# A change to a kernel

A Trainium2 kernel in raw Bass. Each change is traced through the code before it is run; then its result is given, and at the end why.

## The inputs

From the reference program:

~~~python
kernel_name = 'mk_recurrent_d2_jaxref_r8_8d0fa4'
~~~

The reference program's inputs, by name, type and shape:

~~~text
L0_attn_x: float32 [16, 256, 128]
L0_attn_Wq: float32 [128, 128]
L0_attn_Wk: float32 [128, 128]
L0_attn_Wv: float32 [128, 128]
L0_attn_Wf1: float32 [128, 16]
L0_attn_Wf2: float32 [16, 128]
L0_attn_Wbeta: float32 [128, 8]
L0_attn_Wog1: float32 [128, 16]
L0_attn_Wog2: float32 [16, 128]
L0_attn_norm_w: float32 [128]
L0_attn_Wo: float32 [128, 128]
L0_ffn_gate_w: float32 [64, 128]
L0_ffn_gate_bias: float32 [64]
L0_ffn_We_gate: float32 [64, 128, 64]
L0_ffn_We_up: float32 [64, 128, 64]
L0_ffn_We_down: float32 [64, 64, 128]
L0_ffn_Ws_gate: float32 [128, 64]
L0_ffn_Ws_up: float32 [128, 64]
L0_ffn_Ws_down: float32 [64, 128]
L1_attn_wq: float32 [128, 32]
L1_attn_bq: float32 [32]
L1_attn_wqc: float32 [32, 0]
L1_attn_bqc: float32 [0]
L1_attn_wqr: float32 [128, 128]
L1_attn_bqr: float32 [128]
L1_attn_wkv: float32 [128, 32]
L1_attn_bkv: float32 [32]
L1_attn_wkr: float32 [128, 128]
L1_attn_bkr: float32 [128]
L1_attn_wkc: float32 [32, 0]
L1_attn_bkc: float32 [0]
L1_attn_wv: float32 [32, 128]
L1_attn_bv: float32 [128]
L1_attn_wo: float32 [128, 128]
L1_attn_bo: float32 [128]
L1_ffn_gate: float32 [128, 16]
L1_ffn_W1: float32 [16, 128, 256]
L1_ffn_b1: float32 [16, 256]
L1_ffn_W2: float32 [16, 256, 128]
L1_ffn_b2: float32 [16, 128]
~~~

## The kernel

This version passes the check below. Parts that the changes do not touch are left out, as marked.

~~~python
from contextlib import ExitStack
import numpy as np
import concourse.bass as bass
from concourse import mybir
F32 = mybir.dt.float32
F32R = mybir.dt.float32r
BF16 = mybir.dt.bfloat16
ALU = mybir.AluOpType
ACT = mybir.ActivationFunctionType
AX = mybir.AxisListType
P = 128
B, N, D = 16, 256, 128
TP = 32
NT = N // TP
TOK = B * TP
NS = TOK // P
BS = P // TP
# ... lines 18 to 33 left out
H1, HD1, DC1 = 16, 8, 32
# ... lines 35 to 37 left out
        self.base, self.per_tile, self.n = tile * per_tile, per_tile, 0
# ... lines 39 to 43 left out
def layer0(nc, d, scratch, sem):
    z_dram, y_dram, g_dram = scratch
    with ExitStack() as ctx:
        def sb(name, shape, dt=F32):
            return ctx.enter_context(nc.sbuf_tensor(name, shape, dt))
        ident = sb("ident", [P, P])
# ... lines 50 to 69 left out
        xt_hi, xt_lo = ([sb(f"xt_{part}{i}", [P, TOK], F32R) for i in range(2)] for part in ("hi", "lo"))
# ... lines 71 to 85 left out
        RING = 3
# ... lines 87 to 102 left out
        pb = ctx.enter_context(nc.psum_tensor("pb", [P, 5, 512], F32))
        pbf = pb[:, :, :].rearrange("p a b -> p (a b)")
# ... lines 105 to 163 left out
        CH = 16
# ... lines 165 to 167 left out
        def _(sp):
            xr = d["L0_attn_x"].rearrange("(s b) (t n) d -> t b n s d", b=BS, n=TP)
            def load_x(t):
                for b in range(BS):
                    src = xr[bass.ds(t, 1), b].rearrange("o n s d -> (o n) s d")
# ... lines 173 to 187 left out
            def load_chunk(k):
# ... lines 189 to 191 left out
                dst = stages[k % 3]
                if w < 2:
                    src = d[names[w]][c * CH:(c + 1) * CH].rearrange("e i f -> i e f")
# ... lines 195 to 238 left out
        def _(pool):
            pool.memset(eps[:, 0:1], LN_EPS).then_inc(s_eps, 1)
            pool.memset(eps[:, 1:2], RNN_EPS).then_inc(s_eps, 1)
            for k, (w, c) in enumerate(chunks):
# ... lines 243 to 245 left out
                for m, (hi, lo, at, n, off) in enumerate(parts):
                    src = stages[k % 3][:, off:off + n]
# ... lines 248 to 266 left out
        def _(act):
# ... lines 268 to 304 left out
            def tile(t, par, ahead):
# ... lines 306 to 309 left out
                for r in range(SLOTS):
# ... lines 311 to 321 left out
                    dst = (act_g, act_u, act_c)[what][0:n, p % RING, :]
# ... lines 323 to 433 left out
        def _(dve):
            def over(ap, n):
                return ap.unsqueeze(len(ap.shape)).to_broadcast([*ap.shape, n])
# ... lines 437 to 447 left out
            def layer_norm(t, par, stage):
# ... lines 449 to 458 left out
                elif stage == 2:
# ... lines 460 to 462 left out
                    dve.tensor_tensor(xn[:, :, :], xc[:, :, :], over(stat[:, 4, :], D), ALU.mult).then_inc(s_xn, 1)
                else:
                    dve.wait_ge(s_xth, t + 1)
                    dve.tensor_tensor(xt_lo[par][:, :], pb[:, 0, :], xt_hi[par][:, :].bitcast(F32), ALU.subtract).then_inc(s_xtl, 1)
            def route(t):
                c = Count(t, ROUTE)
                dve.wait_ge(s_sc, t + 1)
                dve.tensor_tensor(biased[:, :, :], scores[:, :, :], bias64[:, :].unsqueeze(1).to_broadcast([P, NS, E0]), ALU.add).then_inc(s_rt, 1)
# ... lines 471 to 485 left out
                dve.tensor_tensor(eq, eq, tri[:, :].unsqueeze(1).to_broadcast([P, NS, G0 * G0]), ALU.mult).then_inc(s_rt, 1)
# ... lines 487 to 489 left out
                dve.tensor_reduce(penalty[:, :, :], cmp_gt[:, :, :, :], AX.X, ALU.add).then_inc(s_rt, 1)
                dve.wait_ge(s_rt, c.next())
                dve.tensor_scalar(penalty[:, :, :], penalty[:, :, :], float(TG0), NEG, ALU.is_ge, ALU.mult).then_inc(s_rt, 1)
                dve.wait_ge(s_rt, c.next())
                m4 = masked[:, :, :].rearrange("p s (g e) -> p s g e", g=G0)
                dve.tensor_tensor(m4, biased[:, :, :].rearrange("p s (g e) -> p s g e", g=G0), over(penalty[:, :, :], EG0), ALU.add).then_inc(s_rt, 1)
# ... lines 496 to 508 left out
                dve.tensor_reduce(cw_sum[:, :], cw[:, :, :], AX.X, ALU.add).then_inc(s_rt, 1)
# ... lines 510 to 516 left out
                dve.tensor_tensor(cw[:, :, :], cw[:, :, :], over(cw_sum[:, :], E0), ALU.mult).then_inc(s_rt, 1)
# ... lines 518 to 520 left out
                dve.tensor_tensor(cws[:, :, E0:2 * E0], cw[:, :, :], cws[:, :, 0:E0].bitcast(F32), ALU.subtract).then_inc(s_cws, 1)
# ... lines 522 to 525 left out
            def prepare_norm(t, par):
# ... lines 527 to 530 left out
                dve.tensor_reduce(knorm, prod[:, :, :], AX.X, ALU.add).then_inc(s_kk, 1)
                dve.wait_ge(s_sig, t + 1)
                dve.tensor_scalar(neg_beta, zr[par][:, :, ZB], -2.0, None, ALU.mult).then_inc(s_pr, 1)
            def prepare(t, par):
# ... lines 535 to 541 left out
                dve.tensor_tensor(k, k, over(knorm, HD0), ALU.mult).then_inc(s_pr, 1)
# ... lines 543 to 545 left out
                dve.tensor_tensor(am, prod[:, :, :], over(neg_beta, HD0), ALU.mult).then_inc(s_pr, 1)
                dve.wait_ge(s_pr, c.next())
                for out, a, b in ((along_k, am, k), (q_am, am, q), (q_k, k, q)):
                    dve.tensor_tensor(prod[:, :, :], a, b, ALU.mult).then_inc(s_pr, 1)
                    dve.wait_ge(s_pr, c.next())
                    dve.tensor_reduce(out, prod[:, :, :], AX.X, ALU.add).then_inc(s_pr, 1)
# ... lines 552 to 555 left out
                dve.tensor_tensor(g, k, over(along_k, HD0), ALU.mult).then_inc(s_pr, 1)
                dve.tensor_tensor(prod[:, :, :], k, over(q_am, HD0), ALU.mult).then_inc(s_pr, 1)
# ... lines 558 to 561 left out
                dve.tensor_tensor(prod[:, :, :], g, over(q_k, HD0), ALU.mult).then_inc(s_pr, 1)
# ... lines 563 to 568 left out
            def step(t, par, n):
# ... lines 570 to 578 left out
                dve.tensor_reduce(rs[:, 3, 0:2], products[:, 2:4], AX.X, ALU.add).then_inc(s_st, 1)
                dve.wait_ge(s_st, at + 2)
                dve.tensor_reduce(w3[:, n, :], products[:, 1], AX.X, ALU.add).then_inc(s_st, 1)
                dve.wait_ge(s_st, at + 3)
                dve.tensor_tensor(r, r, z[:, n, VAL:VAL + HD0], ALU.add).then_inc(s_st, 1)
                dve.tensor_tensor(x1, row(ZA), over(w1, HD0), ALU.mult).then_inc(s_st, 1)
                dve.wait_ge(s_st, at + 5)
                dve.tensor_tensor(x2, row(ZK), over(r, HD0), ALU.mult).then_inc(s_st, 1)
# ... lines 587 to 590 left out
            def finish(t, par):
                c = Count(t, POST)
                dve.wait_ge(s_st, (t + 1) * (STEPS * TP))
                dve.tensor_tensor(prod[:, :, :], field(par, VAL), over(q_k, HD0), ALU.mult).then_inc(s_po, 1)
# ... lines 595 to 602 left out
                dve.tensor_reduce(ynorm, prod[:, :, :], AX.X, ALU.add).then_inc(s_yy, 1)
            def finish_norm(t):
# ... lines 605 to 607 left out
                dve.tensor_tensor(yo[:, :, :], yo[:, :, :], over(ynorm, HD0), ALU.mult).then_inc(s_yo, 1)
# ... lines 609 to 632 left out
def layer1(nc, d, scratch, out_dram, sem):
    y_dram, g_dram, x2_dram, g1_dram = scratch
    with ExitStack() as ctx:
        def sb(name, shape, dt=F32):
            return ctx.enter_context(nc.sbuf_tensor("l1_" + name, shape, dt))
        NB = B + 1
        ident = sb("ident", [P, P])
        ident_b, mask_b = sb("ident_b", [P, P], BF16), sb("mask_b", [P, P], BF16)
        rot = sb("rot", [P, P])
        rows = sb("rows", [2 * E1 + 4, P])
# ... lines 643 to 648 left out
        wqk = sb("wqk", [P, 2, 4, D], F32R)
# ... lines 650 to 660 left out
        big0 = sb("big0", [P, E1 * F1], F32R)
        big1 = sb("big1", [P, E1 * F1], F32R)
# ... lines 663 to 665 left out
        qh, ql = sb("qh", [P, B, N], F32R), sb("ql", [P, B, N], F32R)
        kh, kl = sb("kh", [P, B, N], F32R), sb("kl", [P, B, N], F32R)
# ... lines 668 to 675 left out
        xt = [sb(f"xt{i}", [P, 2, TOK], F32R) for i in range(2)]
# ... lines 677 to 681 left out
        row1 = sb("row1", [P, 2, NS])
        gtok = [sb(f"gtok{i}", [P, NS, E1]) for i in range(2)]
        gT = sb("gT", [P, TOK])
# ... lines 685 to 700 stand in the diff
            n = int(np.prod(list(sizes.values())))
            place += n
            assert place <= E1 * F1
            return big2[:, place - n:place].rearrange(pattern, **sizes)
# ... lines 705 to 715 stand in the diff
        outb = ys[:, 2:4, :]
        pb = ctx.enter_context(nc.psum_tensor("l1_pb", [P, 8, 512], F32))
        pbf = pb[:, :, :].rearrange("p a b -> p (a b)")
# ... lines 719 to 722 left out
        s_init = sem("m_constants_set")
# ... lines 724 to 759 left out
        s_rep_ld = sem("a_selectors_loaded")
        s_rep = sem("a_selectors_ready")
# ... lines 762 to 764 left out
        s_ua = sem("a_unit_in_psum")
        s_ua_act = sem("a_unit_read_by_act")
        s_ua_dve = sem("a_unit_read_by_dve")
        s_mc = sem("a_max_chain")
# ... lines 769 to 775 stand in the diff
        s_tb = sem("a_raw_out_transposed")
        s_ot = sem("a_out_ready")
        s_oT_ps, s_oT = sem("a_outT_in_psum"), sem("a_outT_ready")
        s_wo = sem("a_wo_in_psum")
        s_fin = sem("a_final_chain")
        s_done = sem("a_out_final")
# ... lines 782 to 797 stand in the diff
            return s_ua_dve, b * N_DVE + (i + 1 - sum(BY_ACT[:i + 1]))
        block = ctx.enter_context(nc.Block())
        @block.sync
        def _(sp):
            def w(dst, src):
                sp.dma_start(dst, src).then_inc(s_w, 16)
# ... lines 804 to 810 stand in the diff
                for b in range(BS):
                    sp.dma_start(xs[TP * b:TP * (b + 1), :, :], xr[bass.ds(t, 1), b].rearrange("o n s d -> (o n) s d")).then_inc(s_x, 16)
                for s in range(NS):
                    for b in range(BS):
                        src = y_dram[bass.ds(t, 1), (s * BS + b) * H0:(s * BS + b + 1) * H0]
                        sp.dma_start(ys[TP * b:TP * (b + 1), s, :].rearrange("p (h c) -> p h c", h=H0),
                                     src.rearrange("o h n c -> (o n) h c")).then_inc(s_yld, 16)
                sp.dma_start(gs[:, :, :], g_dram[bass.ds(t, 1)].rearrange("o s p c -> (o p) s c")).then_inc(s_gld, 16)
            load(0)
            sp.wait_ge(s_init, 9)
            w(rows[0:2 * E1, :], d["L1_ffn_b1"].rearrange("e (a p) -> (e a) p", a=2))
# ... lines 822 to 842 left out
            def store_tile(dst, src, t, signal):
                r = dst.rearrange("(s b) (t n) d -> t b n s d", b=BS, n=TP)
                for b in range(BS):
                    sp.dma_start(r[bass.ds(t, 1), b].rearrange("o n s d -> (o n) s d"), src[TP * b:TP * (b + 1)]).then_inc(signal, 16)
# ... lines 847 to 857 left out
            with sp.Fori(0, NT - 2) as t:
                pass_x2(t + 1, True)
                store_gate(t)
# ... lines 861 to 870 stand in the diff
            def load_b(b, par):
                view = lambda dram: dram[bass.ds(b, 1)].rearrange("o (k n) d -> n (o k) d", k=2)
                sp.dma_start(x2b[par], view(x2_dram)).then_inc(s_x2l[par], 16)
# ... lines 874 to 886 left out
            sp.wait_ge(s_ost, B * 16)
        @block.gpsimd
        def _(pool):
            zeroed = rows[:, :], wkv[:, :], b2[:, :], wv[:, :], bo[:, :], ones[:, :], gT[:, :]
            for i, (buffer, value) in enumerate((*((z, 0.0) for z in zeroed), (eps[:, 0:1], LN_EPS), (ones[0:1, :], 1.0))):
                if i:
                    pool.wait_ge(s_init, i)
                pool.memset(buffer, value).then_inc(s_init, 1)
            pool.wait_ge(s_init, 9)
            pool.wait_ge(s_w1s, 4)
            pool.memset(ckvT[DC1:DC1 + 1, :, :], 1.0).then_inc(s_init, 1)
            pool.wait_ge(s_init, 10)
            with pool.Fori(0, NT) as t:
                at = bass.ds(t * TP, TP)
                for j, (hi, lo) in enumerate(((qh, ql), (kh, kl))):
                    pool.wait_ge(s_qkh, t * 2 + (j + 1))
                    pool.tensor_tensor(lo[:, :, at], rope[:, 2 * j, :].rearrange("p (b n) -> p b n", n=TP), hi[:, :, at].bitcast(F32), ALU.subtract).then_inc(s_qkl, 1)
            pool.wait_ge(s_w2o, NT * E1)
            pool.memset(ckv_b, 0.0).then_inc(s_init, 1)
            for i in range(2):
                pool.wait_ge(s_init, 11 + 2 * i)
# ... lines 908 to 913 stand in the diff
            act.wait_ge(s_cols_ps, 1)
            act.activation(cols[:, :], pb[:, 0, 0:2 * E1 + 4], ACT.Copy).then_inc(s_cols, 1)
            act.wait_ge(s_cols_ps, 2)
            act.activation(rcols[:, :], pb[:, 1, 0:2], ACT.Copy).then_inc(s_cols, 1)
            act.wait_ge(s_cols, 2)
            act.wait_ge(s_init, 9)
            def front(t, par, stage):
                if stage == "yT":
                    act.wait_ge(s_yt_ps, t + 1)
                    act.activation(yT[:, :], pb[:, 0, :], ACT.Copy, scale=cols[:, 2 * E1 + 2:2 * E1 + 3]).then_inc(s_yt, 1)
                elif stage == "square":
                    act.wait_ge(s_xc, t + 1)
                    act.activation(xn[:, :, :], xc[:, :, :], ACT.Square).then_inc(s_sq, 1)
                elif stage == "sqrt":
                    act.wait_ge(s_var, t + 1)
                    act.activation(stat[:, 3, :], stat[:, 2, :], ACT.Sqrt, bias=eps[:, 0:1], scale=1.0 / D).then_inc(s_std, 1)
                elif stage == "xT":
                    act.wait_ge(s_xt_ps, t + 1)
                    act.activation(xt[par][:, 0, :], pb[:, 0, :], ACT.Copy).then_inc(s_xth, 1)
                elif stage == "exp":
                    act.wait_ge(s_cen, t + 1)
                    act.activation(raw[:, :, :], logits[:, :, :], ACT.Exp).then_inc(s_exp, 1)
            def tile(t, par, ahead):
# ... lines 937 to 942 left out
                act.activation(gT[0:E1, :], pb[0:E1, 1, :], ACT.Copy).then_inc(s_gT, 1)
                act.wait_ge(s_b2, t + 1)
                act.wait_ge(s_g1st, t * (16 * BS))
                act.activation(acc[:, :, :], pb[:, 7, :].rearrange("p (s c) -> p s c", s=NS), ACT.Copy).then_inc(s_acc0, 1)
                for r in range(2 * E1):
# ... lines 948 to 951 left out
                    if r in (6, 8):
                        j = r // 2 - 3
                        act.wait_ge(s_gelu, t * 2 + (j + 1))
                        act.activation((qh, kh)[j][:, :, at], rope[:, 2 * j, :].rearrange("p (b n) -> p b n", n=TP), ACT.Copy).then_inc(s_qkh, 1)
# ... lines 956 to 963 left out
            for stage in ("yT", "square", "sqrt", "xT", "exp"):
                front(0, 0, stage)
            with act.Fori(0, NT // 2 - 1) as i:
# ... lines 967 to 970 left out
            def a_unit(b, par, i):
                if i == 0:
# ... lines 973 to 1000 stand in the diff
                    act.activation(oT[:, :], pb[:, 6, 0:N], ACT.Copy).then_inc(s_oT, 1)
            def both(ba, bx, bo, pa, px, po):
                for i in range(NU):
                    if bo is not None:
# ... lines 1005 to 1016 stand in the diff
                both(i * 2 + 2, i * 2 + 1, i * 2, 0, 1, 0)
                both(i * 2 + 3, i * 2 + 2, i * 2 + 1, 1, 0, 1)
            both(None, B - 1, B - 2, None, 1, 0)
            both(None, None, B - 1, None, None, 1)
        @block.tensor
        def _(pe):
            def mm(out, l, r, start=True, stop=True):
                return pe.matmul(out, l, r, start=start, stop=stop, skip_group_check=True)
            def split3(out, l_hi, l_lo, r_hi, r_lo):
                mm(out, l_hi, r_hi, stop=False)
                mm(out, l_hi, r_lo, start=False, stop=False)
                return mm(out, l_lo, r_hi, start=False)
            pe.wait_ge(s_w, NW * 16)
            pe.transpose(pb[:, 0, 0:2 * E1 + 4], rows[:, :], ident[0:2 * E1 + 4, 0:2 * E1 + 4]).then_inc(s_cols_ps, 1)
            pe.wait_ge(s_cols, 1)
            mm(pb[:, 1, 0:2], rot[:, :], cols[:, 2 * E1:2 * E1 + 2]).then_inc(s_cols_ps, 1)
# ... lines 1033 to 1035 left out
            def front(t, par, stage):
                hi, lo = xt[par][:, 0, :], xt[par][:, 1, :]
# ... lines 1038 to 1054 left out
                else:
# ... lines 1056 to 1059 left out
                    split3(pb[:, 0, :], wkv_hi[:, :], wkv_lo[:, :], hi, lo).then_inc(s_kv_ps, 1)
            def tile(t, par, ahead):
                hi, lo = xt[par][:, 0, :], xt[par][:, 1, :]
                pe.wait_ge(s_acc, t * (NS * E1))
                for j in range(4):
                    split3(pb[:, 2 + j, :], wqk_hi[:, j, :], wqk_lo[:, j, :], hi, lo).then_inc(s_qk_ps, 1)
# ... lines 1066 to 1071 left out
                for e in range(E1 + 1):
                    if ahead and e in PE_AT:
                        front(t + 1, 1 - par, PE_AT[e])
                    if e < E1:
                        for a in range(2):
# ... lines 1077 to 1084 left out
                            split3(pb[:, 2 + r % 3, :], w1_hi[:, at], w1_lo[:, at], hi, lo).then_inc(s_w1o, 1)
# ... lines 1086 to 1090 left out
                    if e > 0:
# ... lines 1092 to 1095 left out
                        for s in range(NS):
                            for a in range(2):
                                last = mm(pb[:, 5 + x % 2, sub[s]], hid[:, (2 * x + a) % HR, sub[s]], w2[:, x, a, :],
                                          start=(a == 0), stop=(a == 1))
                        last.then_inc(s_w2o, 1)
            for stage in PE_AT.values():
                front(0, 0, stage)
            with pe.Fori(0, NT // 2 - 1) as i:
                tile(i * 2, 0, True)
# ... lines 1105 to 1120 stand in the diff
                elif u == "v":
# ... lines 1122 to 1168 stand in the diff
                if i == O_TB:
                    pe.wait_ge(s_raw, b + 1)
                    for g in range(4):
                        for k in range(2):
                            src = o_raw[:, g // 2, N * (g % 2) + P * k:N * (g % 2) + P * (k + 1)]
                            last = pe.transpose(pb[:, 6 + k, P * g:P * (g + 1)], src, ident[:, :])
                    last.then_inc(s_tb, 1)
                if i == O_OT:
                    pe.wait_ge(s_ot, b + 1)
                    for k in range(2):
                        last = pe.transpose(pb[:, 6, P * k:P * (k + 1)], o_tok[:, k, :], ident[:, :])
                    last.then_inc(s_oT_ps, 1)
                if i == O_WO:
                    pe.wait_ge(s_oT, b + 1)
                    for k in range(2):
                        out = pb[:, 7, D * k:D * (k + 1)]
                        mm(out, oT[:, P * k:P * (k + 1)], wo[:, :], stop=False)
                        last = mm(out, ones[:, :], bo[:, :], start=False)
# ... lines 1187 to 1203 stand in the diff
            with pe.Fori(0, B // 2 - 1) as i:
                both(i * 2 + 2, i * 2 + 1, i * 2, 0, 1, 0)
                both(i * 2 + 3, i * 2 + 2, i * 2 + 1, 1, 0, 1)
            both(None, B - 1, B - 2, None, 1, 0)
            both(None, None, B - 1, None, None, 1)
        @block.vector
        def _(dve):
            def over(ap, n):
                return ap.unsqueeze(len(ap.shape)).to_broadcast([*ap.shape, n])
            half = D // 2
            dve.wait_ge(s_w, NW * 16)
            dve.wait_ge(s_init, 9)
            for j in range(2):
                w, hi = wproj[:, j, :], wqk_hi[:, 2 * j, :]
                dve.tensor_copy(hi, w).then_inc(s_prep, 1)
# ... lines 1219 to 1221 left out
                whole = hi.bitcast(F32)
                dve.tensor_tensor(wqk_lo[:, 2 * j, :], w, whole, ALU.subtract).then_inc(s_prep, 1)
                dve.tensor_tensor(wqk_lo[:, 2 * j + 1, 0:half], whole[:, half:D], w[:, half:D], ALU.subtract).then_inc(s_prep, 1)
                dve.tensor_tensor(wqk_lo[:, 2 * j + 1, half:D], w[:, 0:half], whole[:, 0:half], ALU.subtract).then_inc(s_prep, 1)
            dve.tensor_copy(wkv_hi[:, :], wkv[:, :]).then_inc(s_prep, 1)
            dve.tensor_copy(gate_hi[:, :], gate[:, :]).then_inc(s_prep, 1)
            dve.tensor_copy(ident_b[:, :], ident[:, :]).then_inc(s_prep, 1)
            dve.tensor_copy(mask_b[:, :], rope[:, 1, 0:P]).then_inc(s_prep, 1)
# ... lines 1230 to 1236 stand in the diff
                if stage == 0:
                    dve.wait_ge(s_gld, t * 16 + 16)
                    dve.wait_ge(s_x, (t + 1) * (16 * BS))
# ... lines 1240 to 1244 left out
                    dve.tensor_reduce(stat[:, 0, :], xs[:, :, :], AX.X, ALU.add).then_inc(s_ln, 1)
# ... lines 1246 to 1248 left out
                    dve.tensor_tensor(xc[:, :, :], xs[:, :, :], over(stat[:, 1, :], D), ALU.add).then_inc(s_xc, 1)
                elif stage == 1:
                    dve.wait_ge(s_sq, t + 1)
                    dve.tensor_reduce(stat[:, 2, :], xn[:, :, :], AX.X, ALU.add).then_inc(s_var, 1)
                elif stage == 2:
# ... lines 1254 to 1256 left out
                    dve.tensor_tensor(xn[:, :, :], xc[:, :, :], over(stat[:, 4, :], D), ALU.mult).then_inc(s_xn, 1)
                else:
                    dve.wait_ge(s_xth, t + 1)
                    dve.tensor_tensor(xt[par][:, 1, :], pb[:, 0, :], xt[par][:, 0, :].bitcast(F32), ALU.subtract).then_inc(s_xtl, 1)
            def turn(t):
                dve.wait_ge(s_qkl, t * 2)
                at = bass.ds(t * TP, TP)
                for j in range(2):
                    for m, (bias, table) in enumerate(((cols[:, 2 * E1 + j:2 * E1 + j + 1], cosT), (rcols[:, j:j + 1], sinT))):
# ... lines 1266 to 1268 left out
                        dst = rope[:, (2 * j, 1)[m], :].rearrange("p (b n) -> p b n", n=TP)
# ... lines 1270 to 1275 left out
            def centre(t):
                lg = pb[:, 1, 0:NS * E1].rearrange("p (s e) -> p s e", s=NS)
                dve.wait_ge(s_lg, t + 1)
                dve.tensor_reduce(peak, lg, AX.X, ALU.max).then_inc(s_peak, 1)
                dve.wait_ge(s_peak, t + 1)
                dve.tensor_tensor(logits[:, :, :], lg, over(peak, E1), ALU.subtract).then_inc(s_cen, 1)
            def route(t, par):
                c = Count(t, ROUTE)
                dve.wait_ge(s_exp, t + 1)
                dve.tensor_reduce(total, raw[:, :, :], AX.X, ALU.add).then_inc(s_rt, 1)
# ... lines 1286 to 1288 left out
                dve.tensor_tensor(raw[:, :, :], raw[:, :, :], over(total, E1), ALU.mult).then_inc(s_rt, 1)
# ... lines 1290 to 1305 left out
                dve.tensor_reduce(total, raw[:, :, :], AX.X, ALU.add).then_inc(s_rt, 1)
                dve.wait_ge(s_rt, c.next())
                dve.tensor_scalar(total, total, 1e-12, None, ALU.max).then_inc(s_rt, 1)
                dve.wait_ge(s_rt, c.next())
                dve.reciprocal(total, total).then_inc(s_rt, 1)
                dve.wait_ge(s_rt, c.next())
# ... lines 1312 to 1320 stand in the diff
                for e in range(E1):
                    if ahead and e in MIX_AT:
                        mix(t + 1, 1 - par, MIX_AT.index(e))
                    if ahead and e == CENTRE_AT:
                        centre(t + 1)
                    if not ahead and e in SELECT_AT:
                        selectors(SELECT_AT.index(e))
                    dve.wait_ge(s_w2o, t * E1 + (e + 1))
                    for s in range(NS):
                        sub = slice(P * s, P * (s + 1))
# ... lines 1331 to 1343 left out
            for i, ready in enumerate((s_w1, s_w1b)):
                dve.wait_ge(ready, 16)
                n = E1 * F1 // 2
                src = ckvT[:, i * (E1 // 2):(i + 1) * (E1 // 2), :].rearrange("p e f -> p (e f)")
                at = slice(n * i, n * (i + 1))
                dve.tensor_copy(w1_hi[:, at], src).then_inc(s_w1s, 1)
                dve.wait_ge(s_w1s, 2 * i + 1)
                dve.tensor_tensor(w1_lo[:, at], src, w1_hi[:, at].bitcast(F32), ALU.subtract).then_inc(s_w1s, 1)
            with dve.Fori(0, NT // 2 - 1) as i:
                tile(i * 2, 0, True)
                tile(i * 2 + 1, 1, True)
            tile(NT - 2, 0, True)
            tile(NT - 1, 1, False)
# ... lines 1357 to 1378 stand in the diff
                    dve.wait_ge(s_tb, b + 1)
                    dve.reciprocal(rec[:, :, :], raw_o[:, :, :, HD1]).then_inc(s_rec, 1)
                    dve.wait_ge(s_rec, b + 1)
                    o = o_tok.rearrange("p k (h c) -> p k h c", h=H1)
                    for k in range(2):
                        last = dve.tensor_tensor(o[:, k], raw_o[:, k, :, 0:HD1], over(rec[:, k, :], HD1), ALU.mult)
                    last.then_inc(s_ot, 1)
                if i == O_END:
                    dve.wait_ge(s_wo, b + 1)
                    dve.wait_ge(s_g1l[par], n * 16 + 16)
                    dve.tensor_tensor(prodb, pb[:, 7, 0:N].rearrange("p (k c) -> p k c", k=2), g1b[par], ALU.mult).then_inc(s_fin, 1)
# ... lines 1390 to 1406 left out
def build(nc, d, out):
# ... lines 1408 to 1412 left out
    x2 = scratch("x2_scratch", B, N, D)
    g1 = scratch("g1_scratch", B, N, D)
    with ExitStack() as ctx:
        def sem(name):
            return ctx.enter_context(nc.semaphore(name))
        layer0(nc, d, (z, y, g0), sem)
        layer1(nc, d, (y, g0, x2, g1), out, sem)
def constants():
    f = np.float32
    c = {
        "c_ident": np.eye(P, dtype=f),
# ... lines 1424 to 1430 stand in the diff
    angle = np.arange(N, dtype=f)[:, None] * freq[None, :]
    angle = np.concatenate([angle, angle], -1)
    c["c_cosT"] = np.ascontiguousarray(np.cos(angle).T)
    c["c_sinT"] = np.ascontiguousarray(np.sin(angle).T)
    rep = np.zeros((P, 4, 4, P), f)
    for kind, parts in enumerate(((0, 1), (2,), (0, 2), (1,))):
        for h in range(H1):
            for part in parts:
# ... lines 1439 to 1448 stand in the diff
    import concourse.bacc as _bacc
    from concourse.bass_utils import run_bass_kernel_spmd as _run
    nc = _bacc.Bacc("TRN2", target_bir_lowering=False, num_devices=1)
    arrays, d = {}, {}
    for name, a in {**inputs, **constants()}.items():
        if name in UNUSED:
            continue
        a = np.ascontiguousarray(a)
        arrays[f"in_{name}_dram"] = a
        d[name] = nc.dram_tensor(f"in_{name}_dram", a.shape, mybir.dt.from_np(a.dtype), kind="ExternalInput").ap()
    out = nc.dram_tensor("out_0_dram", (B, N, D), F32, kind="ExternalOutput").ap()
# ... lines 1460 to 1462 left out
~~~

## The check

Each version is built for the chip and then run in the instruction-level simulator with its race detector on. The run must end, and the outputs must be finite and agree with the reference within bounds. A version can fail by a data race, a semaphore race, a deadlock, NaN or inf, wrong values, a read of memory that it has not written, or a refusal by the build. The simulator fills memory that was never written with NaN and refuses most reads of bytes that still belong to an earlier tile.

## Change 1, to the kernel above

~~~diff
--- before.py
+++ after.py
@@ -685,16 +685,18 @@
         HR = 4
         hid = sb("hid", [P, HR, TOK])
         acc = sb("acc", [P, NS, D])
-        qb = [b[:, :].rearrange("p (h n) -> p h n", h=H1) for b in (big0, big1)]
-        kr = xt[0][:, :, :].rearrange("p a n -> p (a n)"), wqk[:, :, :, :].rearrange("p a j n -> p (a j n)")
+        GN = 4 * N
+        kr = [big0[:, GN * i:GN * (i + 1)] for i in range(2)]
+        qr = [big0[:, GN * (2 + i):GN * (3 + i)] for i in range(2)]
+        mT = [big1[:, GN * i:GN * (i + 1)] for i in range(2)]
         rep = sb("rep", [P, 4, 4, P], F32R)
         STAGED = 2 * TOK
         rep_stage = rope[:, 0:2, :].rearrange("p a b -> p (a b)")
-        esel = sb("esel", [P, H1, P], F32R)
-        qmask = sb("qmask", [P, 4])
+        minus = sb("minus", [P, P], F32R)
+        pt2 = sb("pt2", [P, 2, 6 * N])
+        turnstile = sb("turnstile", [P, 1])
         mrow = sb("mrow", [P, 2, H1])
-        mhl = sb("mhl", [P, 2, P], F32R)
-        mT = [sb(f"mT{i}", [P, N], F32R) for i in range(2)]
+        mhl = sb("mhl", [P, 2, H1, 32], F32R)
         place = 0
         def carve(pattern, **sizes):
             nonlocal place
@@ -705,11 +707,14 @@
         ckv_b = carve("p (o n) -> p o n", o=1, n=N)[:, 0, :]
         VC = P // 4
         vp = [hid[:, 2 * i:2 * i + 2, :].rearrange("p k (h c) -> p k h c", h=H1) for i in range(2)]
-        pt = carve("p (a n) -> p a n", a=4, n=3 * N)
+        pt = carve("p (a n) -> p a n", a=2, n=6 * N)
         o_raw = rope[:, 0:2, :]
         rec = sb("rec", [P, 2, H1])
         o_tok = carve("p (k c) -> p k c", k=2, c=D)
         oT = carve("p (o n) -> p o n", o=1, n=N)[:, 0, :]
+        def probs(g, k):
+            at = GN * k
+            return (pt, pt2)[g // 2][:, g % 2, at:at + GN // (k + 1)].rearrange("p (j n) -> p j n", j=4)
         x2b = xs[:, 0:2, :], xs[:, 2:4, :]
         g1b = gs[:, 0:2, :], gs[:, 2:4, :]
         prodb = ys[:, 0:2, :]
@@ -769,7 +774,8 @@
         s_mz = sem("a_max_parts_zeroed")
         s_mhl = sem("a_max_split")
         s_st = sem("a_scoresT_in_psum")
-        s_pt = sem("a_probs_ready")
+        s_pt = sem("a_probs_exp")
+        s_cut = sem("a_probs_causal")
         s_pv = sem("a_probs_used")
         s_rec = sem("a_sums_inverted")
         s_raw = sem("a_raw_out_copied")
@@ -782,16 +788,18 @@
         s_ost = sem("a_out_stored")
         PE_AT = {1: "yT", 3: "mix", 9: "xT", 12: "router"}
         ACT_AT = {5: "yT", 12: "square", 15: "sqrt", 20: "xT", 30: "exp"}
-        MIX_AT, CENTRE_AT, SELECT_AT = (3, 5, 6, 9), 13, (8, 10, 12, 14)
-        NW = 21
+        MIX_AT, CENTRE_AT, SELECT_AT = (3, 5, 6, 9), 13, (8, 10, 12)
+        NW = 20
         LN, ROPE, ROUTE = 4, 4, NS + 10
         PREP = 18
-        UNITS = ["k"] * 2 + ["q_dve", "q_act"] + ["max0"] * 8 + ["max1"] * 8 + ["v", "mT"]
+        UNITS = ["k0", "q0", "k1", "q1"] + ["max"] * 8 + ["v", "m0", "m1"]
+        BANK = {0: 0, 1: 1, 2: 0, 3: 1, 12: 0, 13: 1, 14: 0}
+        FREED = {0: 14, 1: 13, 2: 0, 3: 1, 12: 2, 13: 3, 14: 12}
         NU = len(UNITS)
-        BY_ACT = [u in ("k", "q_act", "v", "mT") for u in UNITS]
+        BY_ACT = [u in ("k0", "k1", "v", "m0", "m1") for u in UNITS]
         N_ACT, N_DVE = sum(BY_ACT), NU - sum(BY_ACT)
-        XU = H1 // 2
-        O_RAW, O_TB, O_NORM, O_OT, O_WO, O_END = 0, 1, 3, 5, 6, 7
+        MAX0, NM, XU, X_AT, V_AT = 4, 8, 8, 2, (7, 9, 11, 13)
+        O_RAW, O_TB, O_NORM, O_OT, O_WO, O_END = 0, 1, 2, 4, 5, 6
         def read(b, i):
             if BY_ACT[i]:
                 return s_ua_act, b * N_ACT + sum(BY_ACT[:i + 1])
@@ -804,7 +812,6 @@
             row = lambda name: d[name].rearrange("(o c) -> o c", o=1)
             w(ident[:, :], d["c_ident"])
             w(rot[:, :], d["c_rot"])
-            w(qmask[:, :], d["c_qmask"])
             w(rope[:, 1, 0:P], d["c_mask"])
             xr = d["L0_attn_x"].rearrange("(s b) (t n) d -> t b n s d", b=BS, n=TP)
             def load(t):
@@ -861,10 +868,13 @@
             pass_x2(NT - 1, False)
             store_gate(NT - 2)
             sp.wait_ge(s_qkl, NT * 2)
-            for i in range(4):
+            for i in range(3):
                 if i:
                     sp.wait_ge(s_rep, i)
-                sp.dma_start(rep_stage, d[("c_rep", "c_esel")[i // 2]][:, STAGED * (i % 2):STAGED * (i % 2 + 1)]).then_inc(s_rep_ld, 16)
+                if i < 2:
+                    sp.dma_start(rep_stage, d["c_rep"][:, STAGED * i:STAGED * (i + 1)]).then_inc(s_rep_ld, 16)
+                else:
+                    sp.dma_start(rep_stage[:, 0:P], d["c_minus"]).then_inc(s_rep_ld, 16)
             store_gate(NT - 1)
             sp.wait_ge(s_x2st, NT * (16 * BS))
             sp.wait_ge(s_g1st, NT * 16 * BS)
@@ -908,6 +918,17 @@
                 pool.memset(vp[i], 0.0).then_inc(s_init, 1)
                 pool.wait_ge(s_init, 12 + 2 * i)
                 pool.memset(vp[i][:, :, :, HD1:HD1 + 1], 1.0).then_inc(s_init, 1)
+            pool.memset(turnstile[:, :], 0.0).then_inc(s_init, 1)
+            pool.wait_ge(s_init, 16)
+            def cut(b, g):
+                for k in range(2):
+                    pool.wait_ge(s_pt, b * XU + 2 * g + k + 1)
+                    pool.tensor_tensor(turnstile[:, :], turnstile[:, :], turnstile[:, :], ALU.mult)
+                    diagonal = probs(g, k)[:, :, 0:P]
+                    pool.affine_select(diagonal, diagonal, pattern=[[0, 4], [1, P]], base=0, channel_multiplier=-1, compare_op=ALU.is_ge, fill=0.0).then_inc(s_cut, 1)
+            with pool.Fori(0, B) as b:
+                for g in range(4):
+                    cut(b, g)
         @block.scalar
         def _(act):
             act.wait_ge(s_w, NW * 16)
@@ -973,28 +994,24 @@
                     act.activation(ckv_b[0:DC1 + 1, :], ckvT[0:DC1 + 1, bass.ds(b, 1), :].rearrange("p o n -> p (o n)"), ACT.Copy).then_inc(s_ckb, 1)
                 if not BY_ACT[i]:
                     return
-                src = pb[:, i % 2, :]
+                src, u = pb[:, BANK[i], :], UNITS[i]
                 act.wait_ge(s_ua, b * NU + (i + 1))
-                if UNITS[i] == "k":
-                    act.activation(kr[par][:, 512 * i:512 * (i + 1)], src, ACT.Copy).then_inc(s_ua_act, 1)
-                elif UNITS[i] == "q_act":
-                    for h in range(H1 // 2, H1):
-                        g, j = h // 4 - 2, h % 4
-                        last = act.activation(qb[par][:, h, :], src[:, N * g:N * (g + 1)], ACT.Copy, scale=qmask[:, j:j + 1])
-                    last.then_inc(s_ua_act, 1)
-                elif UNITS[i] == "v":
+                if u == "v":
                     act.activation(vp[par][:, :, :, 0:HD1], src[:, 0:2 * D].rearrange("p (k h c) -> p k h c", k=2, h=H1),
                                    ACT.Copy).then_inc(s_ua_act, 1)
                 else:
-                    act.activation(mT[par][:, :], src[:, 0:N], ACT.Copy).then_inc(s_ua_act, 1)
+                    dst = (kr if u[0] == "k" else mT)[par]
+                    at = 2 * N * int(u[1])
+                    act.activation(dst[:, at:at + 2 * N], src, ACT.Copy).then_inc(s_ua_act, 1)
             def x_unit(b, par, u):
+                g, k = u // 2, u % 2
                 act.wait_ge(s_st, b * XU + (u + 1))
-                act.wait_ge(s_pv, b * (XU // 2) + max(u // 2 - 1, 0))
-                at = 512 * (2 + 2 * (u % 2)) + N
-                act.activation(pt[:, u % 4, :], pbf[:, at:at + 3 * N], ACT.Exp, scale=float(1.0 / np.sqrt(HD1))).then_inc(s_pt, 1)
+                if u == 0:
+                    act.wait_ge(s_pv, b * 4)
+                act.activation(probs(g, k), pb[:, 2:6, N + P * k:2 * N], ACT.Exp, scale=float(1.0 / np.sqrt(HD1))).then_inc(s_pt, 1)
             def o_unit(b, i):
                 if i == O_RAW:
-                    act.wait_ge(s_pv, (b + 1) * (XU // 2))
+                    act.wait_ge(s_pv, (b + 1) * 4)
                     act.activation(o_raw, pb[:, 6:8, :], ACT.Copy).then_inc(s_raw, 1)
                 if i == O_WO:
                     act.wait_ge(s_oT_ps, b + 1)
@@ -1005,12 +1022,12 @@
                         o_unit(bo, i)
                     if ba is not None:
                         a_unit(ba, pa, i)
-                    if bx is not None and i % 2 == 0 and i // 2 < XU:
-                        x_unit(bx, px, i // 2)
+                    if bx is not None and 0 <= i - X_AT < XU:
+                        x_unit(bx, px, i - X_AT)
             act.wait_ge(s_init, 15)
             act.wait_ge(s_w2o, NT * E1)
             act.wait_ge(s_kv, NT)
-            act.wait_ge(s_rep, 4)
+            act.wait_ge(s_rep, 3)
             both(0, None, None, 0, None, None)
             both(1, 0, None, 1, 0, None)
             with act.Fori(0, B // 2 - 1) as i:
@@ -1105,16 +1122,34 @@
                 tile(i * 2 + 1, 1, True)
             tile(NT - 2, 0, True)
             tile(NT - 1, 1, False)
+            def tiled(out, l, r, j, start, stop):
+                rows = slice(32 * j, 32 * (j + 1))
+                return pe.matmul(out, l[rows], r[rows], start=start, stop=stop, skip_group_check=True, tile_position=(32 * j, 0))
             def a_unit(b, par, i):
-                u, bank = UNITS[i], pb[:, i % 2, :]
-                if i >= 2:
-                    pe.wait_ge(*read(b, i - 2))
+                u = UNITS[i]
+                if u == "max":
+                    m = i - MAX0
+                    g, k = m // 2, m % 2
+                    if m == 0 or m == NM // 2:
+                        pe.wait_ge(*read(b, 2 * (g // 2)))
+                        pe.wait_ge(*read(b, 2 * (g // 2) + 1))
+                    if m > 0:
+                        pe.wait_ge(*read(b, i - 1))
+                    for j in range(4):
+                        tiled(pb[:, 2 + j, 0:N], qr[par][:, N * g + P * k:N * g + P * (k + 1)], kr[par][:, N * g:N * (g + 1)], j, True, False)
+                    for j in range(4):
+                        last = mm(pb[:, 2 + j, P * k:P * (k + 1)], ident_b[:, :], mask_b[:, :], start=False)
+                    last.then_inc(s_ua, 1)
+                    return
+                bank = pb[:, BANK[i], :]
+                if FREED[i] < i:
+                    pe.wait_ge(*read(b, FREED[i]))
                 else:
                     pe.wait_ge(s_ua_act, b * N_ACT)
-                if u == "k" or u[0] == "q":
-                    hi, lo, kind = (kh, kl, 2) if u == "k" else (qh, ql, 0)
+                if u[0] == "k" or u[0] == "q":
+                    hi, lo, kind = (kh, kl, 0) if u[0] == "k" else (qh, ql, 2)
                     for g in range(2):
-                        group = 2 * (i % 2) + g
+                        group = 2 * int(u[1]) + g
                         out = bank[:, N * g:N * (g + 1)]
                         mm(out, rep[:, kind, group, :], hi[:, bass.ds(b, 1), :].rearrange("p o n -> p (o n)"), stop=False)
                         last = mm(out, rep[:, kind + 1, group, :], lo[:, bass.ds(b, 1), :].rearrange("p o n -> p (o n)"), start=False)
@@ -1122,47 +1157,34 @@
                     pe.wait_ge(s_ckb, b + 1)
                     for k in range(2):
                         last = mm(bank[:, D * k:D * (k + 1)], ckv_b[:, P * k:P * (k + 1)], wv[:, :])
-                elif u[0:3] == "max":
-                    j, k = i - UNITS.index(u), int(u[3])
-                    if u == "max0" and j == 0:
-                        pe.wait_ge(*read(b, 0))
-                        pe.wait_ge(*read(b, 2))
-                    elif u == "max0" and j == XU // 2:
-                        pe.wait_ge(*read(b, 3))
-                    for m in range(2):
-                        h, out = 2 * j + m, bank[:, N * m:N * (m + 1)]
-                        mm(out, qb[par][:, h, P * k:P * (k + 1)], kr[par][:, N * (h // 4):N * (h // 4 + 1)], stop=False)
-                        last = mm(out[:, P * k:P * (k + 1)], ident_b[:, :], mask_b[:, :], start=False)
                 else:
                     pe.wait_ge(s_mhl, b + 1)
-                    for k in range(2):
-                        last = pe.transpose(bank[:, P * k:P * (k + 1)], mhl[:, k, :].bitcast(F32), ident[:, :])
+                    for g in range(2):
+                        h = 4 * (2 * int(u[1]) + g)
+                        for k in range(2):
+                            src = mhl[:, k, h:h + 4, :].rearrange("p j c -> p (j c)").bitcast(F32)
+                            last = pe.transpose(bank[:, N * g + P * k:N * g + P * (k + 1)], src, ident[:, :])
                 last.then_inc(s_ua, 1)
             def scores_t(b, par, u):
+                g, k = u // 2, u % 2
                 if u == 0:
                     pe.wait_ge(s_ua_act, (b + 1) * N_ACT)
-                    pe.wait_ge(s_pt, b * XU)
-                elif u >= 2:
-                    pe.wait_ge(s_pt, b * XU + (u - 1))
-                bank = 512 * (2 + 2 * (u % 2))
-                for k, m, lo in ((1, 1, N), (1, 0, P), (0, 0, 2 * N), (0, 1, 3 * N)):
-                    h = 2 * u + m
-                    keys = N * (h // 4) + P * k
-                    out = pbf[:, bank + lo:bank + lo + N]
-                    mm(out, kr[par][:, keys:keys + P], qb[par][:, h, :], stop=False)
-                    mm(out, esel[:, h, :], mT[par][:, :], start=False, stop=False)
-                    last = mm(out[:, P * k:P * (k + 1)], mask_b[:, :], ident_b[:, :], start=False)
+                pe.wait_ge(s_pt, b * XU + u)
+                at = slice(N * g, N * (g + 1))
+                for j in range(4):
+                    tiled(pb[:, 2 + j, N:2 * N], kr[par][:, N * g + P * k:N * g + P * (k + 1)], qr[par][:, at], j, True, False)
+                for j in range(4):
+                    last = tiled(pb[:, 2 + j, N:2 * N], minus[:, :], mT[par][:, at], j, False, True)
                 last.then_inc(s_st, 1)
-            def values(b, par, u):
-                pe.wait_ge(s_pt, b * XU + (u + 2))
-                if u == 0:
+            def values(b, par, g):
+                pe.wait_ge(s_cut, b * XU + 2 * (g + 1))
+                if g == 0:
                     pe.wait_ge(s_done, b)
-                out = pb[:, 6 + u // 4, N * (u // 2 % 2):N * (u // 2 % 2 + 1)]
+                out = pb[:, 6 + g // 2, N * (g % 2):N * (g % 2 + 1)]
                 for k in range(2):
+                    p = probs(g, k)
                     for m in range(4):
-                        p = pt[:, (u + m // 2) % 4, :]
-                        p = p[:, P * (m % 2):P * (m % 2 + 1)] if k else p[:, N * (1 + m % 2):N * (2 + m % 2)]
-                        last = pe.matmul(out[VC * m:VC * (m + 1), P * k:N], vp[par][:, k, 2 * u + m, :], p, start=(k == 0), stop=(k == 1),
+                        last = pe.matmul(out[VC * m:VC * (m + 1), P * k:N], vp[par][:, k, 4 * g + m, :], p[:, m, :], start=(k == 0), stop=(k == 1),
                                          skip_group_check=True, tile_position=(0, VC * m))
                 last.then_inc(s_pv, 1)
             def o_unit(b, i):
@@ -1187,17 +1209,15 @@
                     last.then_inc(s_wo, 1)
             def both(ba, bx, bo_, pa, px, po):
                 for i in range(NU):
-                    if bx is not None and i % 2 == 0:
-                        u = i // 2
-                        if u < XU:
-                            scores_t(bx, px, u)
-                        if u % 2 == 0 and 0 <= u - 4 < XU:
-                            values(bx, px, u - 4)
+                    if bx is not None and 0 <= i - X_AT < XU:
+                        scores_t(bx, px, i - X_AT)
+                    if bx is not None and i in V_AT:
+                        values(bx, px, V_AT.index(i))
                     if bo_ is not None:
                         o_unit(bo_, i)
                     if ba is not None:
                         a_unit(ba, pa, i)
-            pe.wait_ge(s_rep, 4)
+            pe.wait_ge(s_rep, 3)
             pe.wait_ge(s_qkl, NT * 2)
             both(0, None, None, 0, None, None)
             both(1, 0, None, 1, 0, None)
@@ -1230,7 +1250,7 @@
             dve.wait_ge(s_prep, 16)
             dve.tensor_tensor(wkv_lo[:, :], wkv[:, :], wkv_hi[:, :].bitcast(F32), ALU.subtract).then_inc(s_prep, 1)
             dve.tensor_tensor(gate_lo[:, :], gate[:, :], gate_hi[:, :].bitcast(F32), ALU.subtract).then_inc(s_prep, 1)
-            dve.memset(mhl[:, :, :].bitcast(F32), 0.0).then_inc(s_mz, 1)
+            dve.memset(mhl[:, :, :, :].bitcast(F32), 0.0).then_inc(s_mz, 1)
             dve.wait_ge(s_mz, 1)
             dve.wait_ge(s_cols, 2)
             def mix(t, par, stage):
@@ -1312,9 +1332,12 @@
                 dve.tensor_tensor(gtok[par][:, :, :], raw[:, :, :], over(total, E1), ALU.mult).then_inc(s_gt, 1)
                 c.check()
             def selectors(i):
-                dst = (rep[:, :, :, :].rearrange("p k g r -> p (k g r)"), esel[:, :, :].rearrange("p h m -> p (h m)"))[i // 2]
                 dve.wait_ge(s_rep_ld, 16 * (i + 1))
-                dve.tensor_copy(dst[:, STAGED * (i % 2):STAGED * (i % 2 + 1)], rep_stage).then_inc(s_rep, 1)
+                if i < 2:
+                    dst = rep[:, :, :, :].rearrange("p k g r -> p (k g r)")
+                    dve.tensor_copy(dst[:, STAGED * i:STAGED * (i + 1)], rep_stage).then_inc(s_rep, 1)
+                else:
+                    dve.tensor_copy(minus[:, :], rep_stage[:, 0:P]).then_inc(s_rep, 1)
             def experts(t, par, ahead):
                 dve.wait_ge(s_gt, t + 1)
                 dve.wait_ge(s_acc0, t + 1)
@@ -1357,22 +1380,19 @@
             def a_unit(b, par, i):
                 if BY_ACT[i]:
                     return
-                src, u = pb[:, i % 2, :], UNITS[i]
+                u = UNITS[i]
                 dve.wait_ge(s_ua, b * NU + (i + 1))
-                if u == "q_dve":
-                    for g in range(2):
-                        q = src[:, N * g:N * (g + 1)].unsqueeze(1).to_broadcast([P, 4, N])
-                        last = dve.tensor_tensor(qb[par][:, 4 * g:4 * (g + 1), :], q, over(qmask[:, :], N), ALU.mult)
-                    last.then_inc(s_ua_dve, 1)
+                if u[0] == "q":
+                    at = 2 * N * int(u[1])
+                    dve.tensor_copy(qr[par][:, at:at + 2 * N], pb[:, BANK[i], :]).then_inc(s_ua_dve, 1)
                     return
-                j, k = i - UNITS.index(u), int(u[3])
-                src = src.rearrange("p (h n) -> p h n", h=2)[:, :, 0:P * (k + 1)]
-                dve.tensor_reduce(mrow[:, k, 2 * j:2 * j + 2], src, AX.X, ALU.max).then_inc(s_ua_dve, 1)
-                if i == NU - 3:
+                g, k = (i - MAX0) // 2, (i - MAX0) % 2
+                dve.tensor_reduce(mrow[:, k, 4 * g:4 * (g + 1)], pb[:, 2:6, 0:P * (k + 1)], AX.X, ALU.max).then_inc(s_ua_dve, 1)
+                if i == MAX0 + NM - 1:
                     dve.wait_ge(s_ua_dve, (b + 1) * N_DVE)
-                    dve.tensor_copy(mhl[:, :, 0:H1], mrow[:, :, :]).then_inc(s_mc, 1)
+                    dve.tensor_copy(mhl[:, :, :, 0], mrow[:, :, :]).then_inc(s_mc, 1)
                     dve.wait_ge(s_mc, b + 1)
-                    dve.tensor_tensor(mhl[:, :, H1:2 * H1], mrow[:, :, :], mhl[:, :, 0:H1].bitcast(F32), ALU.subtract).then_inc(s_mhl, 1)
+                    dve.tensor_tensor(mhl[:, :, :, 1], mrow[:, :, :], mhl[:, :, :, 0].bitcast(F32), ALU.subtract).then_inc(s_mhl, 1)
             def o_unit(b, par, n, i):
                 if i == O_NORM:
                     raw_o = pb[:, 6:8, :].rearrange("p k (h c) -> p k h c", h=H1)
@@ -1424,7 +1444,6 @@
         "c_onehot": np.tile(np.eye(E0, dtype=f), (2, 1)),
         "c_tri": np.tril(np.ones((G0, G0), f), -1).reshape(-1),
         "c_rot": np.roll(np.eye(P, dtype=f), D // 2, axis=1) * np.where(np.arange(P) < D // 2, 1, -1).astype(f)[:, None],
-        "c_qmask": np.repeat(np.eye(4, dtype=f), P // 4, axis=0),
         "c_mask": np.where(np.arange(P)[None, :] > np.arange(P)[:, None], f(NEG), f(0)),
     }
     freq = (1.0 / 10000.0 ** (np.arange(0, D, 2, dtype=f) / f(D))).astype(f)
@@ -1439,10 +1458,9 @@
                 for i in range(HD1):
                     rep[h * HD1 + i, kind, h // 4, 32 * (h % 4) + HD1 * part + i] = 1
     c["c_rep"] = rep.reshape(P, -1)
-    esel = np.zeros((P // H1, H1, H1, P), f)
-    for h in range(H1):
-        esel[0:2, h, h, :] = -1
-    c["c_esel"] = esel.reshape(P, -1)
+    minus = np.zeros((4, 32, P), f)
+    minus[:, 0:2, :] = -1
+    c["c_minus"] = minus.reshape(P, P)
     return c
 UNUSED = ("L1_attn_wq", "L1_attn_bq", "L1_attn_wqc", "L1_attn_bqc", "L1_attn_wkc", "L1_attn_bkc")
 def kernel(**inputs):
~~~

### Trace

1. Hunks in order.
- Buffers: `qb`, `esel`, `qmask` go. `kr` and `qr` are quarters of `big0`, `mT` is two quarters of `big1`. New: `minus`, `pt2`, `turnstile`, a wider `mhl`, and `probs(g, k)`.
- Semaphores: `s_pt` now means exp done; `s_cut` is new.
- Schedule: 15 units with `BANK` and `FREED`; `NW` 21 to 20.
- SP: one DMA fewer in `s_w`, three selector loads.
- Pool: `turnstile` memset and the `cut` loop.
- ACT: `a_unit`, `x_unit`, `o_unit` counts.
- PE: `tiled`, max into banks 2 to 5 columns 0:256, `scores_t` into the same banks columns 256:512, `values`.
- DVE: `mhl` memset, `selectors`, `a_unit`.
- Constants: `c_minus` replaces `c_qmask` and `c_esel`.

2. Sizes. `GN` = 1024. The old rearrange of `big0` to 16 x 256 fixes 4096 columns; `kr` takes 0:2048 and `qr` 2048:4096, so they fit exactly. `mT` takes 0:2048 of `big1`. `pt` is 2 x 1536, the same 3072 columns as before. `probs(g,0)` is 0:1024 as 4 x 256, and `probs(g,1)` is 1024:1536 as 4 x 128. New SBUF is about +12288 +3072 +512 +4 bytes against -8192 -2048 -16, near +5.5 KiB. The total cannot be formed because other allocations are left out.

3. Counts. `N_ACT` = 5, `N_DVE` = 10, `NU` = 15. Removing the qmask load matches `NW` = 20. Selectors: SP waits `s_rep` 1 and 2 before reusing `rep_stage`; DVE waits 16, 32, 48; PE and ACT wait 3. These agree.

4. Banks 0 and 1. Units 0 and 1 have `FREED` 14 and 13, which are larger, so they wait `s_ua_act` >= b*5, meaning m0 and m1 of the previous batch are read. Units 2 and 3 wait for 0 and 1; unit 12 for 2, 13 for 3, 14 for 12. Each bank is read out before its next write.

5. Values. Rows 32j+0 and 32j+1 of `mT` hold the high and low max of head 4g+j, since the transpose of `mhl[:, k, h:h + 4, :]` puts (j, c) on partition 32j+c. `minus` is -1 on just those rows, so the subtraction is right. `rep` kinds are swapped between q and k, and the three part products remain. `affine_select` keeps query minus key >= 0 on the diagonal block, for k=0 and k=1 alike. The math closes.

6. Deadlock. In `both(b+1, b, b-1)`, `scores_t(u)` sits at i = u+2 and waits `s_pt` >= 8b+u, given by ACT's `x_unit(u-1)` at i = u+1. `values(g)` at i = 7+2g needs `s_cut` 2(g+1), from exps issued at i = 2+2g and 3+2g. `values(0)` waits `s_done` >= b, from `O_END` at i = 6 on DVE, which needs `s_wo` from PE at i = 5. No cycle appears.

7. Reuse of `pt` and `pt2`. `x_unit(0)` waits `s_pv` >= 4b, so all four groups of the previous batch are consumed. Each (g, k) then has its own place within the batch. That closes the buffer question.

8. Can max and scores touch one bank at once? At i = 4 PE issues `scores_t(2)`, whose last matmul raises `s_st` to 8b+3. PE then runs `a_unit(4)`, max m=0, which waits only on `read(b, 0)` and `read(b, 1)`. It writes `pb[:, 2 + j, 0:N]`, that is banks 2, 3, 4, 5.

ACT, released by `act.wait_ge(s_st, b * XU + (u + 1))`, reads `pb[:, 2:6, N + P * k:2 * N]` in the same four banks on all partitions. The max path has no wait on `s_pt`: for m > 0 it waits `read(b, i - 1)`, a DVE count. Nothing orders that PE write with that ACT read. The bytes are disjoint, but the bank and quadrants are the same.

9. The other direction. At i = 5, `scores_t(3)` waits `s_pt` for `x_unit(2)` only and then writes columns 256:512 of banks 2 to 5. DVE meanwhile, released by `s_ua` of unit 4, runs `dve.tensor_reduce(mrow[:, k, 4 * g:4 * (g + 1)], pb[:, 2:6, 0:P * (k + 1)], ...)`. No wait of `scores_t` names `s_ua_dve`. DVE's reduce and ACT's exp can also read the same banks together.

The Trainium skill (PSUM page) states that a TensorE write with a ScalarE or VectorE access, and ScalarE with VectorE reads, on one bank and quadrant collide even at disjoint columns, and that the hardware does not stall. The old schedule had max units in banks 0 and 1 and scores alternating between bank pairs 2,3 and 4,5 with a wait per pair, which kept the engines apart.

10. When is it first met? `both(0, None, None, ...)` has no scores. `both(1, 0, None, ...)` has both, from i = 4 on, for eight units, and every later batch repeats it. ACT starts its exp just as PE, with units 0 and 1 already read, begins max. The overlap is likely on the normal schedule.

11. `turnstile`. `pool.tensor_tensor(turnstile[:, :], turnstile[:, :], turnstile[:, :], ALU.mult)` has no increment, and the next trip reads what it wrote with no wait between. The Trainium skill (GPSIMD page) says consecutive Pool instructions are no barrier between cores, but each core here reads only its own partitions, so silicon order holds per core. For a detector that demands a semaphore for same-engine read-after-write this is a second candidate. The surrounding Pool code does wait between overlapping memsets, as with `vp[i]`.

12. Row tiles. The four `tiled` matmuls with positions (32j, 0) go to four different banks, so the row-tile collision does not arise. `first_mm` in bank 2+j clears the bits over columns 256:512 too, but each scores group is issued whole before the next max group and PE completes in order, so no open group is harmed.

13. Forecast. Values, counts and slots close. The two findings are the shared banks 2 to 5 between PE, ACT and DVE, met in the second `both`, and the unsynchronised `turnstile`. Both belong to the class of unordered accesses. The bank sharing ranks first, as no printed wait separates the engines. A pass would require that the race detector judges by bytes only and orders Pool by its queue.

Verdict before the run: it fails with a data race (chance of passing: 35 in 100).

### Result

The version failed with a data race.

~~~text
RaceCondition: Single-core race (core 0)
READ(l1_turnstile) without proper synchronization with prior op WRITE(l1_turnstile) which is Pool instruction #580, but this READ is only synchronized with Pool instructions through #579.
Prior Instruction I-9166 :  PL TensorTensor wait:S[a_probs_exp]>=R[Pool_tmp_9163] out=[dt.float32@l1_turnstile_set:[[1, 128], [1, 1]]] in=[dt.float32@l1_turnstile_set:[[1, 128], [1, 1]], dt.float32@l1_turnstile_set:[[1, 128], [1, 1]]] op=AluOpType.mult 
Current Instruction I-9171 :  PL TensorTensor wait:S[a_probs_exp]>=R[Pool_tmp_9168] out=[dt.float32@l1_turnstile_set:[[1, 128], [1, 1]]] in=[dt.float32@l1_turnstile_set:[[1, 128], [1, 1]], dt.float32@l1_turnstile_set:[[1, 128], [1, 1]]] op=AluOpType.mult 
~~~

## Trying a fix

Step 11 names this fault: the READ of l1_turnstile in I-9171 follows the WRITE in I-9166, Pool instruction #580, and is synchronized only through #579. Each `cut` trip needs the previous trip's completion; its `affine_select`, queued behind that write, already raises `s_cut`.

~~~diff
--- before.py
+++ after.py
@@ -923,4 +923,5 @@
             def cut(b, g):
                 for k in range(2):
+                    pool.wait_ge(s_cut, b * XU + 2 * g + k)
                     pool.wait_ge(s_pt, b * XU + 2 * g + k + 1)
                     pool.tensor_tensor(turnstile[:, :], turnstile[:, :], turnstile[:, :], ALU.mult)
~~~

Before trip 8b + 2g + k of `cut`, exactly that many `s_cut` increments have been issued, so the new wait can always be met, starting from zero. It covers the earlier turnstile write, which stands before the counted `affine_select` in the same queue. No count or space changes. The risk is a hidden second fault, chiefly the sharing of banks 2 to 5 that steps 8 and 9 describe, or a value error in later units. Chance of passing: 72 in 100.

The patched version failed with a data race.

~~~text
PsumBankConflict: PSUM bank conflict (core 0): Activation READ(l1_pb) and the earlier PE WRITE(l1_pb) both use PSUM bank 2, partitions 0-31, and nothing orders them: the earlier instruction is PE instruction #4798 and engine Activation is only synchronized with PE instructions through #4793. Two engines may not access one 2048-byte PSUM bank within the same 32-partition quadrant at the same time, reads included and whether or not their bytes overlap (here partitions 0-127 on PE and 0-127 on Activation): the bank is one single-ported RAM per partition and the hardware does not arbitrate. On trn2 the NEFF runs to completion and NRT reports TRAINIUM_NC_ERROR_TYPE_PSUM_COLLISION (NRT_EXEC_COMPLETED_WITH_ERR, code 1004), a colliding read can return corrupted data and a colliding Activation or DVE write is mostly dropped; measured for every pairing of a PE write, an Activation read or write and a DVE read or write in one block, clean across quadrants and across banks. Order the two with a semaphore wait, or put them on different banks. (neuron-cc's scheduler fences such pairs, in a pass co
~~~

### A second try, on top of the first

The turnstile race is gone; a second fault that it hid now shows. Activation's READ of bank 2 in `x_unit` is unordered with PE WRITE #4798, being synchronized with PE only through #4793. If #4793 is likely the last `scores_t` matmul, four `tiled` max writes follow and #4798 is the mask matmul into bank 2. The change put max units and scores in banks 2 to 5. Steps 8 and 9 hold: max waits for no `s_pt`, and `scores_t` for no `s_ua_dve`. PE has to wait for the exp before each max, and for the DVE reduce before the next scores. Both waits on PE also part the exp and reduce reads, through `s_st` and `s_ua`. `both` knows both batches, so the waits belong there. The message is cut in its last sentence.

~~~diff
--- before.py
+++ after.py
@@ -1212,4 +1212,6 @@
                 for i in range(NU):
                     if bx is not None and 0 <= i - X_AT < XU:
+                        if ba is not None and i > MAX0:
+                            pe.wait_ge(*read(ba, i - 1))
                         scores_t(bx, px, i - X_AT)
                     if bx is not None and i in V_AT:
@@ -1217,4 +1219,6 @@
                     if bo_ is not None:
                         o_unit(bo_, i)
+                    if ba is not None and bx is not None and MAX0 <= i < X_AT + XU:
+                        pe.wait_ge(s_pt, bx * XU + (i - X_AT + 1))
                     if ba is not None:
                         a_unit(ba, pa, i)
~~~

Banks 2 to 5 now alternate: scores, exp, max, reduce, next scores. The exp awaited at trip i is the one whose scores PE issued in that trip, and the reduce belongs to trip i - 1, so no cycle appears. After trip 9 no exp is outstanding, and `scores_t(0)` already waits for its own batch's units through m1. Counts and space stay. Risks are DVE's left-out order in `both`, another hidden conflict, or wrong values. Chance of passing: 80 in 100.

The patched version passed the check.

The run confirms that both faults, as the checker reports them, are gone and the values agree; nothing was run on a chip. The two PE waits were tested only together, and the `s_ua_dve` one is not proven alone. The shared banks are kept, but exp no longer overlaps the next max, nor reduce the next scores. Waiting on `s_cut` also holds each multiply behind the previous `affine_select`, more than the `turnstile` pair needs.

## Why change 1 failed

By the first message, Pool's queue order alone does not count as synchronisation for the checker: a Pool instruction that reads what an earlier one wrote needs a wait or an explicit drain that covers it. Before the change there was no `turnstile` and no `cut` loop, and `pool.wait_ge(s_init, 16)` covers only the memset.

On a chip this pair is harmless: the GPSIMD page's hazard concerns partitions that a different core wrote, and both instructions start at the same partition over all 128, so each core reads its own write. The value is also always 0 x 0, and no printed line uses it. Here only the checker objects.

The second fault falls under another rule, which the message and the Trainium skill's PSUM page share: two engines need an order wherever they use one bank in one quadrant, disjoint bytes included. That one is real on a chip, where colliding reads can return wrong data.

The trace in hindsight. The forecast was right, but its leading cause was not the one reported first: step 11 named that line, as a "second candidate".

Step 13 is false in its order: "The bank sharing ranks first"; the first message reports `turnstile`. Step 10 is false in "for eight units": scores run at i = 2 to 9 and max at 4 to 11, so both are issued in six, 4 to 9. Step 11 is false as written in "with no wait between": `pool.wait_ge(s_pt, b * XU + 2 * g + k + 1)` stands between the two multiplies, but it counts ACT's exps and does not cover the earlier write.

The bank sharing of steps 8 and 9 was real: the second run reported the pair of step 8, the PE write against the exp read. No run reported step 9's pairs with DVE. The patched version passes with the same banks, because PE now waits for the exp before max and for the reduce before the next scores.

To carry over. When a change adds a Pool instruction that reads what an earlier Pool instruction wrote, in the same trip or an earlier one, check that a semaphore wait or an explicit drain before the read covers that write; here the wait on ACT's `s_pt` did not order Pool with itself for this checker. Check shared PSUM by bank and quadrant as well, not by bytes.
